# A change to a kernel

A Trainium2 kernel in raw Bass. Each change is traced through the code before it is run; then its result is given, and at the end why.

## The inputs

From the reference program:

~~~python
kernel_name = 'mk_conv_seq_d2_conv_nchw96_r4_8a7427'
~~~

The reference program's inputs, by name, type and shape:

~~~text
x: float32 [32, 24, 56, 56]
L0_conv_conv_w: float32 [24, 1, 7, 7]
L0_conv_conv_b: float32 [24]
L0_conv_ln_g: float32 [24]
L0_conv_ln_b: float32 [24]
L0_conv_w1: float32 [24, 96]
L0_conv_b1: float32 [96]
L0_conv_w2: float32 [96, 24]
L0_conv_b2: float32 [24]
L0_conv_layer_scale: float32 [24, 1, 1]
L1_conv_fc1_w: float32 [24, 24]
L1_conv_fc1_b: float32 [24]
L1_conv_fc1_s: float32 [24]
L1_conv_fc1_t: float32 [24]
L1_conv_ew: float32 [48, 48]
L1_conv_eb: float32 [48]
L1_conv_es: float32 [48]
L1_conv_et: float32 [48]
L1_conv_fc2_w: float32 [24, 48]
L1_conv_fc2_b: float32 [24]
L1_conv_fc2_s: float32 [24]
L1_conv_fc2_t: float32 [24]
~~~

## The kernel

This version passes the check below.

~~~python
import concourse.bass as bass
import concourse.mybir as mybir
from contextlib import ExitStack
B, C, HW = 32, 24, 56
F = 4 * C
O = 2 * C
KS = 7
PAD = KS // 2
WS = 8
NN = WS * WS
NB = 8
IMG = HW * HW
CHAN = C * IMG
G = 4
Q = B // (2 * G)
SR = WS
L = SR * HW
NS = HW // SR
NI = Q * NS
NSTEP = 2 * NI
WX = HW // WS
NBLK = 4
LB = L // NBLK
NU = NI * WX
GR = 64 + O
W2 = HW // 2
NSH = (KS + 1) // 2
NCB = 4
ICH = B // 2
KC = 64 + HW
ZL = 2 * HW - 1
NEG = -16384.0
NY = 3
AHEAD = 4
NX = 3
COLS = {}
_at = 0
for _name, _n in (("center", 128), ("mean4", G), ("norm4", G), ("ident", 128), ("negi", NN), ("row_j", 1),
                  ("keep", 1), ("one", 1), ("side", 2),
                  ("w1", F), ("w2", 32), ("ls_row", 32), ("ln_g", 1), ("ln_b", 1), ("b1", 1), ("b2", 1), ("ls", 1),
                  ("conv_b", C),
                  ("fc1", 128), ("s1", 1), ("b1f", 1), ("t1", 1),
                  ("edge_p", G * O), ("edge_a", O), ("edge_b", O), ("edge_t", O), ("es_row", O),
                  ("fc2", 64), ("s2_row", 64), ("s2", 1), ("b2f", 1), ("t2", 1)):
    COLS[_name] = (_at, _n)
    _at += _n
NCOL = _at
def build(nc, x, zfilt, params, out):
    F32, BF, U16 = mybir.dt.float32, mybir.dt.bfloat16, mybir.dt.uint16
    ALU, ACT = mybir.AluOpType, mybir.ActivationFunctionType
    ctx = ExitStack()
    with ctx:
        def sb(name, shape, dt=F32):
            return ctx.enter_context(nc.sbuf_tensor(name, shape, dt))
        def sem(name):
            return ctx.enter_context(nc.semaphore(name))
        def at_least(eng, s, count):
            if isinstance(count, int) and count <= 0:
                return
            eng.wait_ge(s, count)
        conv_d = nc.dram_tensor("conv_d", (C, 2, HW, B, W2), F32, kind="Internal").ap()
        x1_d = nc.dram_tensor("x1_d", (NI, G, 2 * C, L), F32, kind="Internal").ap()
        idx_d = nc.dram_tensor("idx_d", (2 * WX, 2, NN, 2, 2 * NB), U16, kind="Internal").ap()
        par = sb("par", [128, NCOL])
        def P(name):
            a, n = COLS[name]
            return par[:, a:a + n]
        toep = [sb(f"toep{i}", [KC, NSH, KC]) for i in range(NCB)]
        xrows = sb("xrows", [128, NCB, B, HW + 2 * PAD])
        xrow = [xrows[:, i, :, :] for i in range(NCB)]
        flat = xrows[:, :, :, :].rearrange("p n b w -> p (n b w)")
        NBUF = 4
        NH = 4
        ht = sb("ht", [128, NBUF, L])
        xt = sb("xt", [128, NBUF, L])
        x1o = sb("x1o", [128, NBUF, L])
        sq = sb("sq", [128, L])
        hcs = sb("hcs", [128, NBUF, L])
        ve = sb("ve", [LB, NBLK * G])
        rs = sb("rs", [LB, NBLK * G])
        rse = sb("rse", [LB, 2, NBLK, G, 32])
        cvo = [t[0:KC, 2 * i:2 * i + 2, :].rearrange("p a l -> p (a l)") for t in (x1o, hcs) for i in range(2)]
        hn = sb("hn", [128, 2, L])
        gl = flat[0:F, 0:2 * G * L].rearrange("p (k g l) -> p k g l", k=2, g=G)
        hr = flat[:, 2 * G * L:(2 * G + 2 * NH) * L].rearrange("p (a l) -> p a l", l=L)
        w1g = sb("w1g", [128, F])
        w2s = sb("w2s", [F, 32])
        b1s = sb("b1s", [F, 1])
        b2s = sb("b2s", [128, 1])
        mhalf = sb("mhalf", [128, WX * G])
        c1 = sb("c1", [128, 1])
        wp = sb("wp", [128, G, O])
        wq = sb("wq", [128, O])
        ws = sb("ws", [128, O])
        f2 = sb("f2", [128, 2, 64])
        c2 = sb("c2", [128, 1])
        identb = sb("identb", [128, 128], BF)
        nidentb = sb("nidentb", [128, 128], BF)
        negb = sb("negb", [128, G, NN], BF)
        x1t = ht[:, :, :].rearrange("p (b u) l -> p b u l", b=2)
        x1r = xt[:, :, :].rearrange("p (b u) l -> p b u l", b=2)
        outs = x1o[:, :, :].rearrange("p (b u) l -> p b u l", b=2)
        yb = sb("yb", [128, NY, WX, 2, NN])
        xc = sb("xc", [128, WX, 2, NN])
        xa = sb("xa", [128, 2, WX, 2, 2, NN])
        rnt = sb("rnt", [128, WX, 2, NN])
        xs = sb("xs", [128, 2, WX, 2, NN])
        sq2 = sb("sq2", [128, 2 * L])
        nv = sb("nv", [128, WX * G])
        hsq = sb("hsq", [128, WX * G])
        rn = sb("rn", [128, WX * G])
        rne = sb("rne", [128, WX, G, 32])
        t8 = sb("t8", [128, 2, G, NB])
        idx = sb("idx", [128, NX, G, NB], U16)
        idxb = sb("idxb", [128, NX, NN, G, NB], U16)
        onehot = sb("onehot", [128, 2, NN, G, NB], BF)
        pb = sb("pb", [128, 3, 3, G, O], BF)
        pf = sb("pf", [128, 2, G * O])
        rest = sb("rest", [128, G * O])
        gel = sb("gel", [GR, 2, G, NN, NB])
        top = sb("top", [GR, 2, G, NN])
        og = sb("og", [GR, 2, G, WX, NN])
        bank = ctx.enter_context(nc.psum_tensor("bank", [128, 8, 512], F32))
        par_in, zeroed, mhalf_set = sem("par_in"), sem("zeroed"), sem("mhalf_set")
        ready, lnb_dot, edge_set = sem("ready"), sem("lnb_dot"), sem("edge_set")
        conv_in = [sem(f"conv_in{i}") for i in range(NCB)]
        conv_dup, conv_zeroed, toep_zeroed = sem("conv_dup"), sem("conv_zeroed"), sem("toep_zeroed")
        conv_mm = sem("conv_mm")
        conv_evac_a, conv_evac_v = sem("conv_evac_a"), sem("conv_evac_v")
        conv_out = [sem(f"conv_out{i}") for i in range(NCB)]
        h_in = [sem(f"h_in{i}") for i in range(NH)]
        x_in = [sem(f"x_in{i}") for i in range(2)]
        x1_out = [sem(f"x1_out{i}") for i in range(2)]
        ctr_d, var_d, mm1_d, mm2_d = sem("ctr_d"), sem("var_d"), sem("mm1_d"), sem("mm2_d")
        sq_d, gelu_d, ve_d, pow_d, hn_d, x1_dn = (sem("sq_d"), sem("gelu_d"), sem("ve_d"), sem("pow_d"), sem("hn_d"),
                                                  sem("x1_dn"))
        hcs_d, rse_d, rb_d = sem("hcs_d"), sem("rse_d"), sem("rb_d")
        s = {}
        for name in ("fc1_mm", "y_done", "ysq_done", "norm_mm", "nv_done", "rn_done", "hrn_done", "rne_done", "rn_mm", "rnt_done",
                     "xa_done", "xs_done", "dist_mm", "p_mm", "hi_done", "pf_done", "rest_done", "mid_done", "lo_done",
                     "t8_done", "idx_done", "onehot_done", "gat_mm", "self_mm", "selfg_done", "gel_done", "top_done",
                     "og_done", "fc2_mm", "fin_done"):
            s[name] = sem("g_" + name)
        x1t_in = [sem(f"x1t_in{i}") for i in range(2)]
        x1r_in = [sem(f"x1r_in{i}") for i in range(2)]
        final_out = [sem(f"final_out{i}") for i in range(2)]
        idx_out = sem("idx_out")
        idx_in = [sem(f"idx_in{i}") for i in range(NX)]
        CL = ICH * W2
        EARLY = (0, 2)
        EB = (0, 1, 5, 6)
        DB = 2
        MA, MB = 7, 4
        block = ctx.enter_context(nc.Block())
        @block.sync
        def _(sp):
            def load_channel(c, b):
                sp.dma_start(xrow[b][0:HW, :, PAD:PAD + HW], x[:, c, :, :].rearrange("b h w -> h b w")
                             ).then_inc(conv_in[b], 16)
                for pi, po, s0, kx0 in ((0, 0, 0, 0), (1, 1, 0, 0), (1, 0, 0, 1), (0, 1, 1, 1)):
                    src = zfilt[c, kx0:KS, 0:HW]
                    n = (KS - kx0 + 1) // 2
                    band = bass.AP(tensor=src.tensor, offset=src.offset, ap=[[1, HW], [2 * ZL, n], [1, HW]])
                    sp.dma_start(toep[b][64 * pi:64 * pi + HW, s0:s0 + n, 64 * po:64 * po + HW], band
                                 ).then_inc(conv_in[b], 16)
            def store_channel(c, b):
                sp.wait_ge(conv_evac_a, c + 1)
                sp.wait_ge(conv_evac_v, c + 1)
                for p in range(2):
                    sp.dma_start(conv_d[c, p, :, :, :].rearrange("h b v -> h (b v)"), cvo[b][64 * p:64 * p + HW, :]
                                 ).then_inc(conv_out[b], 16)
            for b in range(NCB):
                sp.wait_ge(conv_zeroed, b + 1)
                sp.wait_ge(toep_zeroed, b + 1)
                load_channel(b, b)
                if b == 1:
                    sp.dma_start(par[:, :], params).then_inc(par_in, 16)
            with sp.Fori(0, C // NCB - 1) as j:
                for b in range(NCB):
                    sp.wait_ge(conv_mm, NCB * j + (b + 1))
                    load_channel(NCB * j + (NCB + b), b)
                    store_channel(NCB * j + b, b)
            for b in range(NCB):
                store_channel(C - NCB + b, b)
            for b in range(NCB):
                sp.wait_ge(conv_out[b], 32 * (C // NCB))
            sp.wait_ge(zeroed, 1)
            def load_h(i, b):
                q, st = i // NS, i % NS
                at_least(sp, ctr_d, 2 * (i - (NH - 1)))
                for g in range(G):
                    sp.dma_start(hr[32 * g:32 * g + C, 2 * b:2 * b + 2, :].rearrange("c a l -> c (a l)").rearrange(
                                     "c (p h w) -> c p h w", p=2, w=2 * W2),
                                 conv_d[:, :, bass.ds((NS - 1) * SR - SR * st, SR), bass.ds(8 * q + 2 * g, 2), :].rearrange(
                                     "c p h u v -> c p h (u v)")).then_inc(h_in[b], 16)
            def load_x(i, b):
                q, st = i // NS, i % NS
                at_least(sp, x1_dn, 2 * (i - 1))
                for g in range(G):
                    sp.dma_start(xt[32 * g:32 * g + C, 2 * b:2 * b + 2, :],
                                 x[bass.ds(8 * q + 2 * g, 2), :, bass.ts(st, SR), :].rearrange("u c h w -> c u (h w)")
                                 ).then_inc(x_in[b], 16)
            def store_x1(i, b):
                sp.wait_ge(x1_dn, 2 * (i + 1))
                for g in range(G):
                    sp.dma_start(x1_d[i, g, :, :].rearrange("(u c) l -> c u l", u=2),
                                 x1o[32 * g:32 * g + C, 2 * b:2 * b + 2, :]).then_inc(x1_out[b], 16)
            for b in range(2):
                load_h(b, b)
            for b in range(2):
                load_x(b, b)
            for b in range(2, NH):
                load_h(b, b)
            with sp.Fori(0, NI // NH - 1) as j:
                for b in range(NH):
                    load_h(NH * j + (b + NH), b)
                    store_x1(NH * j + b, b % 2)
                    load_x(NH * j + (b + 2), b % 2)
            for b in range(2):
                store_x1(NI - 4 + b, b)
                load_x(NI - 2 + b, b)
            def load_iter(i, b):
                at_least(sp, s["fc1_mm"], 2 * (i - 1))
                for g in range(G):
                    sp.dma_start(x1t[32 * g:32 * g + C, b, :, :],
                                 x1_d[i, g, :, :].rearrange("(u c) l -> c u l", u=2)).then_inc(x1t_in[b], 16)
            def load_res(i, b):
                at_least(sp, s["fin_done"], 2 * (i - 1))
                for p in range(2):
                    sp.dma_start(x1r[64 * p:64 * p + 2 * C, b, :, :], x1_d[i, p:G:2, :, :].rearrange("a c l -> c a l")
                                 ).then_inc(x1r_in[b], 16)
            def store_iter(i, b):
                q, st = i // NS, i % NS
                sp.wait_ge(s["fin_done"], 2 * (i + 1))
                for p in range(2):
                    for u in range(2):
                        dst = out[bass.ds(8 * q + (2 * p + u), 2, 4), :, bass.ts(st, SR), :]
                        sp.dma_start(dst.rearrange("a c h w -> c a (h w)"), outs[64 * p + C * u:64 * p + C * u + C, b, :, :]
                                     ).then_inc(final_out[b], 16)
            def pass_idx(m):
                k, r = m % NX, m % (2 * WX)
                sp.wait_ge(s["idx_done"], G * (m + 1))
                for p in range(2):
                    sp.dma_start(idx_d[r, :, :, p, :].rearrange("u i e -> i u e"),
                                 idx[NN * p:NN * p + NN, k, :, :].rearrange("p (u t) e -> p u (t e)", u=2)
                                 ).then_inc(idx_out, 16)
                sp.wait_ge(idx_out, 32 * (m + 1))
                for h in range(2):
                    half = idx_d[r, h, :, :, :]
                    spread = bass.AP(tensor=half.tensor, offset=half.offset, ap=[[0, NN], [1, NN * G * NB]])
                    sp.dma_start(idxb[NN * h:NN * h + NN, k, :, :, :].rearrange("p i s k -> p (i s k)"), spread
                                 ).then_inc(idx_in[k], 16)
            for b in range(2):
                sp.wait_ge(x1_out[b], 16 * G * (NI // 2 - 1))
                load_iter(b, b)
                store_x1(NI - 2 + b, b)
            for b in range(2):
                load_res(b, b)
            for b in range(2):
                sp.wait_ge(x1_out[b], 16 * G * (NI // 2))
            def sp_slot(n):
                i, wx = divmod(n, WX)
                if wx == 0 and i + 3 < NI:
                    load_iter(i + 3, (i + 3) % 2)
                if wx == 3 and i >= 1:
                    store_iter(i - 1, (i - 1) % 2)
                    if i + 1 < NI:
                        load_res(i + 1, (i + 1) % 2)
                if n + AHEAD < NU:
                    pass_idx(n + AHEAD)
            load_iter(2, 0)
            for n in range(AHEAD):
                pass_idx(n)
            for n in range(NU):
                sp_slot(n)
            store_iter(NI - 1, 1)
            for b in range(2):
                sp.wait_ge(final_out[b], 64 * (NI // 2))
        @block.gpsimd
        def _(pool):
            for b in range(NCB):
                nc.gpsimd.memset(xrow[b][:, :, :], 0.0).then_inc(conv_zeroed, 1)
            nc.gpsimd.memset(mhalf[:, :], -0.5).then_inc(mhalf_set, 1)
            nc.gpsimd.memset(rse[:, :, :, :, :], 0.0)
            nc.gpsimd.memset(rne[:, :, :, :], 1.0)
            for t in (ht, xt):
                last = nc.gpsimd.memset(t[:, :, :], 0.0)
            last.then_inc(zeroed, 1)
            pool.wait_ge(mhalf_set, 1)
            def inv_std(m):
                pool.wait_ge(ve_d, m + 1)
                at_least(pool, rse_d, m)
                nc.gpsimd.tensor_tensor(rs[:, :], ve[:, :], mhalf[0:LB, 0:NBLK * G], ALU.pow).then_inc(pow_d, 1)
            inv_std(0)
            with pool.Fori(1, NSTEP) as m:
                inv_std(m)
            def inv_norm(i):
                pool.wait_ge(s["nv_done"], i + 1)
                at_least(pool, s["rne_done"], i)
                nc.gpsimd.tensor_tensor(rn[:, :], nv[:, :], mhalf[:, :], ALU.pow).then_inc(s["rn_done"], 1)
            def scale_y(i, k):
                lo, hi = ((0, 4), (4, WX))[k]
                pool.wait_ge(s["rnt_done"], 2 * i + (k + 1))
                at_least(pool, s["xs_done"], 6 * (i - 1) + 3 * (k + 1))
                y = i % NY
                nc.gpsimd.tensor_tensor(xc[:, lo:hi, :, :].rearrange("p w u i -> p (w u i)"),
                                        rnt[:, lo:hi, :, :].rearrange("p w u i -> p (w u i)"),
                                        yb[:, y, lo:hi, :, :].rearrange("p w u i -> p (w u i)"), ALU.mult
                                        ).then_inc(s["xa_done"], 1)
            def split(m):
                part = pb[:, m % 3, :, :, :].rearrange("p t g o -> p t (g o)")
                pool.wait_ge(s["pf_done"], m + 1)
                at_least(pool, s["lo_done"], m)
                nc.gpsimd.tensor_tensor(rest[:, :], pf[:, m % 2, :], part[:, 0, :], ALU.subtract).then_inc(s["rest_done"], 1)
                pool.wait_ge(s["rest_done"], m + 1)
                nc.gpsimd.tensor_copy(part[:, 1, :], rest[:, :]).then_inc(s["mid_done"], 1)
                pool.wait_ge(s["mid_done"], m + 1)
                nc.gpsimd.tensor_tensor(part[:, 2, :], rest[:, :], part[:, 1, :], ALU.subtract).then_inc(s["lo_done"], 1)
            def pool_slot(n):
                i, wx = divmod(n, WX)
                if 0 <= n + 2 < NU:
                    split(n + 2)
                if wx == 5 and i + 2 < NI:
                    inv_norm(i + 2)
                if wx == 0 and i + 1 < NI:
                    scale_y(i + 1, 0)
                if wx == 1 and i + 1 < NI:
                    scale_y(i + 1, 1)
            inv_norm(0)
            for k in range(2):
                scale_y(0, k)
            for n in range(-2, NU):
                pool_slot(n)
        @block.scalar
        def _(act):
            act.wait_ge(par_in, 16)
            def conv_leave(j, b):
                act.wait_ge(conv_mm, NCB * j + (b + 1))
                at_least(act, conv_out[b], 32 * j)
                nc.scalar.activation(cvo[b][:, 0:CL], bank[0:KC, 2 * b, 0:CL], ACT.Identity,
                                     bias=P("conv_b")[0:KC, bass.ds(NCB * j + b, 1)], scale=1.0
                                     ).then_inc(conv_evac_a, 1)
            for b in range(NCB):
                conv_leave(0, b)
            with act.Fori(1, C // NCB) as j:
                for b in range(NCB):
                    conv_leave(j, b)
            def square(m, r):
                act.wait_ge(ctr_d, m + 1)
                nc.scalar.activation(sq[:, :], bank[:, 0, 0:L], ACT.Square).then_inc(sq_d, 1)
                at_least(act, hn_d, m - NBUF + 1)
                nc.scalar.copy(hcs[:, r % NBUF, :], bank[:, 0, 0:L]).then_inc(hcs_d, 1)
            def gelu(m, r):
                at_least(act, mm2_d, m - 1)
                for g in range(G):
                    act.wait_ge(mm1_d, G * m + (g + 1))
                    nc.scalar.activation(gl[:, r % 2, g, :], bank[0:F, 3 + g, 0:L], ACT.Gelu, bias=b1s[:, 0:1],
                                         scale=1.0).then_inc(gelu_d, 1)
            act.wait_ge(ready, 1)
            act.wait_ge(zeroed, 1)
            for m in range(3):
                square(m, m)
            for m in range(NBUF):
                square(m + 3, m + 3)
                gelu(m, m)
            with act.Fori(1, NSTEP // NBUF - 1) as j:
                for r in range(NBUF):
                    square(NBUF * j + (r + 3), r + 3)
                    gelu(NBUF * j + r, r)
            def make_y(i, u, where):
                act.wait_ge(s["fc1_mm"], 2 * i + (u + 1))
                nc.scalar.activation(yb[:, i % NY, :, u, :], bank[:, where, 0:L].rearrange("p (w i) -> p w i", w=WX),
                                     ACT.Identity, bias=c1[:, 0:1],
                                     scale=P("s1")).then_inc(s["y_done"], 1)
            def square_y(i):
                act.wait_ge(s["y_done"], 2 * (i + 1))
                nc.scalar.activation(sq2[:, :], yb[:, i % NY, :, :, :].rearrange("p w u i -> p (w u i)"), ACT.Square
                                     ).then_inc(s["ysq_done"], 1)
            def take_norm(i, k, where):
                lo, hi = ((0, 4), (4, WX))[k]
                act.wait_ge(s["rn_mm"], 2 * i + (k + 1))
                nc.scalar.copy(rnt[:, lo:hi, :, :].rearrange("p w u i -> p (w u i)"),
                               bank[:, where, 0:(hi - lo) * 2 * NN]).then_inc(s["rnt_done"], 1)
            def stationary(i, k):
                lo, hi = ((0, 4), (4, WX))[k]
                act.wait_ge(s["xa_done"], 2 * i + (k + 1))
                nc.scalar.activation(xs[:, i % 2, lo:hi, :, :].rearrange("p w u i -> p (w u i)"),
                                     xc[:, lo:hi, :, :].rearrange("p w u i -> p (w u i)"), ACT.Identity,
                                     bias=P("one"), scale=P("keep")).then_inc(s["xs_done"], 1)
            def one_side(i, k, t):
                lo, hi = ((0, 4), (4, WX))[k]
                act.wait_ge(s["xa_done"], 2 * i + (k + 1))
                nc.scalar.activation(xa[:, i % 2, lo:hi, :, t, :].rearrange("p w u i -> p (w u) i"),
                                     xc[:, lo:hi, :, :].rearrange("p w u i -> p (w u) i"), ACT.Copy,
                                     scale=P("side")[:, t:t + 1]).then_inc(s["xs_done"], 1)
            def self_gelu(i, x):
                act.wait_ge(s["self_mm"], G * i + (x + 1))
                nc.scalar.activation(og[:, i % 2, x, :, :].rearrange("p w i -> p (w i)"),
                                     bank[0:GR, (MA, MB)[x % 2], 0:L], ACT.Gelu).then_inc(s["selfg_done"], 1)
            def leave_p(m):
                act.wait_ge(s["p_mm"], m + 1)
                nc.scalar.copy(pb[:, m % 3, 0, :, :].rearrange("p g o -> p (g o)"), bank[:, 3, 0:G * O]
                               ).then_inc(s["hi_done"], 1)
                at_least(act, s["lo_done"], m - 1)
                act.wait_ge(s["hi_done"], m + 1)
                nc.scalar.copy(pf[:, m % 2, :], bank[:, 3, 0:G * O]).then_inc(s["pf_done"], 1)
            def edge_gelu(n, k, t):
                act.wait_ge(s["gat_mm"], G * n + (t + 1))
                if t == 0:
                    at_least(act, s["top_done"], n - 1)
                nc.scalar.activation(gel[:, k, t, :, :].rearrange("p i k -> p (i k)"), bank[0:GR, EB[t], :], ACT.Gelu
                                     ).then_inc(s["gel_done"], 1)
            def act_slot(n):
                i, wx = divmod(n, WX)
                k = n % 2
                gather = n >= 0
                if gather:
                    for t in range(G):
                        edge_gelu(n, k, t)
                if 0 <= n + 2 < NU:
                    leave_p(n + 2)
                if wx == 0 and i + 1 < NI:
                    take_norm(i + 1, 0, MA)
                if wx == 0 and i + 2 < NI:
                    make_y(i + 2, 0, MB)
                if wx == 1 and i + 1 < NI:
                    take_norm(i + 1, 1, MA)
                    stationary(i + 1, 0)
                if wx == 2 and i + 1 < NI:
                    one_side(i + 1, 0, 0)
                    one_side(i + 1, 0, 1)
                if wx == 3 and i >= 0 and i + 2 < NI:
                    make_y(i + 2, 1, MA)
                if wx == 3 and i + 1 < NI:
                    stationary(i + 1, 1)
                if wx == 4 and i + 2 < NI:
                    square_y(i + 2)
                if wx == 4 and i + 1 < NI:
                    self_gelu(i + 1, 0)
                if wx == 5 and i + 1 < NI:
                    self_gelu(i + 1, 1)
                    one_side(i + 1, 1, 0)
                    one_side(i + 1, 1, 1)
                if wx == 6 and i + 1 < NI:
                    self_gelu(i + 1, 2)
                    self_gelu(i + 1, 3)
            for m in range(NSTEP - NBUF, NSTEP):
                if m + 3 < NSTEP:
                    square(m + 3, m + 3)
                gelu(m, m)
                if m == NSTEP - 3:
                    for u in range(2):
                        make_y(0, u, EARLY[u])
                    square_y(0)
            for k in range(2):
                take_norm(0, k, EARLY[k])
            stationary(0, 0)
            one_side(0, 0, 0)
            one_side(0, 0, 1)
            make_y(1, 0, MB)
            make_y(1, 1, MA)
            for n in range(-AHEAD, NU):
                act_slot(n)
        @block.vector
        def _(dve):
            for b in range(NCB):
                nc.vector.memset(toep[b][:, :, :], 0.0).then_inc(toep_zeroed, 1)
            nc.vector.memset(bank[:, 0:7, L:512], 0.0)
            def duplicate(j, b):
                dve.wait_ge(conv_in[b], 80 * (j + 1))
                nc.vector.tensor_copy(xrow[b][64:64 + HW, :, 0:HW + 2 * PAD - 1], xrow[b][0:HW, :, 1:HW + 2 * PAD]
                                      ).then_inc(conv_dup, 1)
            def conv_leave(j, b):
                dve.wait_ge(conv_mm, NCB * j + (b + 1))
                at_least(dve, conv_out[b], 32 * j)
                nc.vector.tensor_scalar(cvo[b][:, CL:2 * CL], bank[0:KC, 2 * b + 1, 0:CL],
                                        P("conv_b")[0:KC, bass.ds(NCB * j + b, 1)], None, ALU.add
                                        ).then_inc(conv_evac_v, 1)
            for b in range(NCB):
                duplicate(0, b)
            dve.wait_ge(par_in, 16)
            conv_leave(0, 0)
            def conv_round(j):
                for b in range(NCB):
                    duplicate(j, b)
                    if b < NCB - 1:
                        conv_leave(j - 1, b + 1)
                    else:
                        conv_leave(j, 0)
            conv_round(1)
            with dve.Fori(2, C // NCB) as j:
                conv_round(j)
            for b in range(1, NCB):
                conv_leave(C // NCB - 1, b)
            dve.wait_ge(lnb_dot, 1)
            nc.vector.tensor_tensor(b1s[:, :], bank[0:F, 6, 0:1], P("b1")[0:F, :], ALU.add)
            nc.vector.tensor_scalar(w1g[:, :], P("w1"), P("ln_g"), None, ALU.mult)
            nc.vector.tensor_tensor(w2s[:, :], P("w2")[0:F, :], P("ls_row")[0:F, :], ALU.mult)
            nc.vector.tensor_tensor(b2s[:, :], P("b2"), P("ls"), ALU.mult)
            nc.vector.scalar_tensor_tensor(c1[:, :], P("b1f"), P("s1"), P("t1"), ALU.mult, ALU.add)
            esb = P("es_row").unsqueeze(1).broadcast_to([128, G, O])
            nc.vector.tensor_tensor(wp[:, :, :], P("edge_p").rearrange("p (s o) -> p s o", o=O), esb, ALU.mult)
            nc.vector.tensor_tensor(wq[:, :], P("edge_a"), P("edge_b"), ALU.subtract)
            nc.vector.tensor_tensor(ws[:, :], P("edge_a"), P("es_row"), ALU.mult).then_inc(edge_set, 1)
            dve.wait_ge(edge_set, 1)
            nc.vector.tensor_tensor(wq[:, :], wq[:, :], P("es_row"), ALU.mult)
            nc.vector.tensor_tensor(ws[:, :], ws[:, :], P("edge_t"), ALU.add).then_inc(edge_set, 1)
            dve.wait_ge(edge_set, 2)
            nc.vector.tensor_tensor(wq[:, :], wq[:, :], P("edge_t"), ALU.add)
            nc.vector.tensor_tensor(f2[:, 0, :], P("fc2"), P("s2_row"), ALU.mult)
            for k in range(2):
                nc.vector.tensor_tensor(f2[:, 1, C * k:C * (k + 1)], P("fc2")[:, C * (1 - k):C * (2 - k)],
                                        P("s2_row")[:, C * (1 - k):C * (2 - k)], ALU.mult)
            nc.vector.tensor_tensor(f2[:, 1, 2 * C:64], P("fc2")[:, 2 * C:64], P("s2_row")[:, 2 * C:64], ALU.mult)
            nc.vector.scalar_tensor_tensor(c2[:, :], P("b2f"), P("s2"), P("t2"), ALU.mult, ALU.add)
            nc.vector.tensor_copy(identb[:, :], P("ident"))
            nc.vector.tensor_scalar(nidentb[:, :], P("ident"), -1.0, None, ALU.mult)
            nc.vector.tensor_copy(negb[:, :, :], P("negi").unsqueeze(1).broadcast_to([128, G, NN])).then_inc(ready, 1)
            dve.wait_ge(ready, 1)
            dve.wait_ge(zeroed, 1)
            def add_eps(m):
                dve.wait_ge(var_d, m + 1)
                at_least(dve, pow_d, m)
                nc.vector.tensor_scalar(ve[:, :], bank[0:LB, 2, 0:NBLK * G], 1e-5, None, ALU.add).then_inc(ve_d, 1)
            def spread_std(m, r):
                dve.wait_ge(pow_d, m + 1)
                at_least(dve, rb_d, m - 1)
                nc.vector.tensor_copy(rse[:, r % 2, :, :, 0:C].rearrange("p k g c -> p (k g) c"),
                                      rs[:, :].unsqueeze(2).broadcast_to([LB, NBLK * G, C])).then_inc(rse_d, 1)
            def normalise(m, r):
                dve.wait_ge(rb_d, m + 1)
                dve.wait_ge(hcs_d, m + 1)
                at_least(dve, mm1_d, G * (m - 1))
                nc.vector.tensor_tensor(hn[:, r % 2, :], bank[:, 1, 0:L], hcs[:, r % NBUF, :], ALU.mult
                                        ).then_inc(hn_d, 1)
            def residual(m, r, old):
                dve.wait_ge(mm2_d, m + 1)
                dve.wait_ge(x_in[r % NBUF // 2], 16 * G * (old + 1))
                at_least(dve, x1_out[r % NBUF // 2], 16 * G * old)
                nc.vector.scalar_tensor_tensor(x1o[:, r % NBUF, :], bank[:, 7, 0:L], b2s[:, 0:1],
                                               xt[:, r % NBUF, :], ALU.add, ALU.add).then_inc(x1_dn, 1)
            def mlp_slot(m, r, old, first=False):
                end = NSTEP if isinstance(m, int) else 1 << 30
                now = m if isinstance(m, int) else 0
                if now + 1 < end:
                    normalise(m + 1, r + 1)
                if not first:
                    residual(m - 1, (r - 1) % NBUF, old)
                if now + 2 < end:
                    spread_std(m + 2, r)
                if now + 3 < end:
                    add_eps(m + 3)
            add_eps(0)
            spread_std(0, 0)
            add_eps(1)
            spread_std(1, 1)
            normalise(0, 0)
            add_eps(2)
            for m in range(NBUF):
                mlp_slot(m, m, 0, first=m == 0)
            mlp_slot(NBUF, 0, 0)
            with dve.Fori(1, NSTEP // NBUF - 1) as j:
                for r in range(1, NBUF + 1):
                    mlp_slot(NBUF * j + r, r, j)
            def norms(i, bk=MA):
                dve.wait_ge(s["norm_mm"], i + 1)
                at_least(dve, s["rn_done"], i)
                nc.vector.tensor_scalar(nv[:, :], bank[:, bk, 0:WX * G], 1e-24, None, ALU.max)
                nc.vector.tensor_scalar(hsq[:, :], bank[:, bk, 0:WX * G], -0.5, None, ALU.mult).then_inc(s["nv_done"], 1)
            def spread_norm(i):
                dve.wait_ge(s["rn_done"], i + 1)
                at_least(dve, s["rn_mm"], 2 * i)
                nc.vector.tensor_tensor(hsq[:, :], hsq[:, :], rn[:, :], ALU.mult).then_inc(s["hrn_done"], 1)
                nc.vector.tensor_copy(rne[:, :, :, 0:C].rearrange("p w g c -> p (w g) c"),
                                      rn[:, :].unsqueeze(2).broadcast_to([128, WX * G, C]))
                dve.wait_ge(s["hrn_done"], i + 1)
                nc.vector.tensor_tensor(rne[:, :, :, C].rearrange("p w g -> p (w g)"), hsq[:, :], rn[:, :], ALU.mult
                                        ).then_inc(s["rne_done"], 1)
            def dist_of(t):
                return bank[:, DB, NN * t:NN * t + NN]
            def top8(m):
                for t in range(G):
                    nc.vector.max(t8[:, m % 2, t, :], dist_of(t)).then_inc(s["t8_done"], 1)
            def find8(m):
                for t in range(G):
                    nc.vector.max_index(idx[:, m % NX, t, :], t8[:, m % 2, t, :], dist_of(t)).then_inc(s["idx_done"], 1)
            def make_onehot(m):
                dve.wait_ge(idx_in[m % NX], 32 * (m // NX + 1))
                nc.vector.tensor_scalar(onehot[:, m % 2, :, :, :].rearrange("p i s k -> p (i s k)"),
                                        idxb[:, m % NX, :, :, :].rearrange("p i s k -> p (i s k)"), P("row_j"), None,
                                        ALU.is_equal).then_inc(s["onehot_done"], 1)
            def reduce(n, k):
                dve.wait_ge(s["gel_done"], G * (n + 1))
                nc.vector.tensor_reduce(top[:, k, :, :], gel[:, k, :, :, :], axis=mybir.AxisListType.X, op=ALU.max
                                        ).then_inc(s["top_done"], 1)
            def with_self(n, k, i, wx, b):
                dve.wait_ge(s["top_done"], n + 1)
                if wx == 0:
                    dve.wait_ge(s["selfg_done"], G * (i + 1))
                here = og[:, b, :, wx, :]
                nc.vector.tensor_tensor(here, here, top[:, k, :, :], ALU.max).then_inc(s["og_done"], 1)
            def final(i, b, old, a):
                dve.wait_ge(s["fc2_mm"], 2 * (2 * i + (a + 1)))
                if a == 0:
                    dve.wait_ge(x1r_in[b], 32 * (old + 1))
                    at_least(dve, final_out[b], 64 * old)
                nc.vector.scalar_tensor_tensor(outs[:, b, a, :], bank[:, MB, 0:L], c2[:, 0:1], x1r[:, b, a, :],
                                               ALU.add, ALU.add).then_inc(s["fin_done"], 1)
            def dve_slot(n):
                i, wx = divmod(n, WX)
                k = n % 2
                if n >= 1:
                    reduce(n - 1, 1 - k)
                if wx == 5 and i + 2 < NI:
                    norms(i + 2)
                if wx == 2 and i >= 1:
                    final(i - 1, (i - 1) % 2, (i - 1) // 2, 0)
                if wx == 3 and i >= 1:
                    final(i - 1, (i - 1) % 2, (i - 1) // 2, 1)
                if -1 <= n < NU - 1:
                    make_onehot(n + 1)
                if n >= 1:
                    with_self(n - 1, 1 - k, (n - 1) // WX, (n - 1) % WX, (n - 1) // WX % 2)
                if wx == 6 and i + 2 < NI:
                    spread_norm(i + 2)
                if n + AHEAD < NU:
                    dve.wait_ge(s["dist_mm"], n + AHEAD + 1)
                    top8(n + AHEAD)
                    dve.wait_ge(s["t8_done"], G * (n + AHEAD + 1))
                    find8(n + AHEAD)
            for m in range(NSTEP - NBUF + 1, NSTEP):
                mlp_slot(m, m % NBUF, (m - 1) // NBUF)
                if m == NSTEP - 2:
                    norms(0, EARLY[0])
            spread_norm(0)
            residual(NSTEP - 1, NBUF - 1, NSTEP // NBUF - 1)
            for n in range(-AHEAD, 0):
                dve_slot(n)
            for b in range(2):
                dve.wait_ge(x1_out[b], 16 * G * (NI // 2))
            for n in range(NU):
                dve_slot(n)
            reduce(NU - 1, (NU - 1) % 2)
            with_self(NU - 1, (NU - 1) % 2, NI - 1, WX - 1, (NI - 1) % 2)
            for a in range(2):
                final(NI - 1, (NI - 1) % 2, (NI - 1) // 2, a)
        @block.tensor
        def _(pe):
            mm = nc.tensor.matmul
            def conv_channel(j, b):
                pe.wait_ge(conv_dup, NCB * j + (b + 1))
                at_least(pe, conv_evac_a, NCB * j + (b - NCB + 1))
                at_least(pe, conv_evac_v, NCB * j + (b - NCB + 1))
                for sh in range(NSH):
                    for ch in range(2):
                        last = mm(bank[0:KC, 2 * b + ch, 0:CL].rearrange("p (b v) -> p b v", v=W2), toep[b][:, sh, :],
                                  xrow[b][0:KC, ICH * ch:ICH * (ch + 1), 2 * sh:2 * sh + HW - 1:2],
                                  start=sh == 0, stop=sh == NSH - 1)
                last.then_inc(conv_mm, 1)
            for b in range(NCB):
                conv_channel(0, b)
            with pe.Fori(1, C // NCB) as j:
                for b in range(NCB):
                    conv_channel(j, b)
            pe.wait_ge(par_in, 16)
            pe.wait_ge(conv_evac_v, C)
            pe.wait_ge(conv_evac_a, C)
            mm(bank[0:F, 6, 0:1], P("w1")[0:C, :], P("ln_b")[0:C, :], start=True, stop=True).then_inc(lnb_dot, 1)
            pe.wait_ge(ready, 1)
            pe.wait_ge(zeroed, 1)
            def centre(m, r, old):
                b = r // 2 % NH
                pe.wait_ge(h_in[b], 16 * G * (old + 1))
                at_least(pe, hcs_d, m)
                mm(bank[:, 0, 0:L].rearrange("c (h v p) -> c h v p", p=2, v=W2), P("center"),
                   hr[:, 2 * b:2 * b + 2, :].rearrange("c a l -> c (a l)").rearrange(
                       "c (p h u v) -> c u h v p", p=2, u=2, v=W2)[:, r % 2, ::-1, :, :], start=True, stop=True
                   ).then_inc(ctr_d, 1)
            def variance(m):
                pe.wait_ge(sq_d, m + 1)
                at_least(pe, ve_d, m)
                for k in range(NBLK):
                    last = mm(bank[0:LB, 2, G * k:G * k + G], sq[:, LB * k:LB * k + LB], P("mean4"), start=True, stop=True)
                last.then_inc(var_d, 1)
            def turn_std(m, r):
                pe.wait_ge(rse_d, m + 1)
                at_least(pe, hn_d, m)
                for k in range(NBLK):
                    last = mm(bank[:, 1, LB * k:LB * k + LB], rse[:, r % 2, k, :, :].rearrange("p g c -> p (g c)"),
                              P("ident")[0:LB, 0:LB], start=True, stop=True)
                last.then_inc(rb_d, 1)
            def expand(m, r):
                pe.wait_ge(hn_d, m + 1)
                for g in range(G):
                    at_least(pe, gelu_d, G * (m - 1) + (g + 1))
                    mm(bank[0:F, 3 + g, 0:L], w1g[32 * g:32 * g + C, :], hn[32 * g:32 * g + C, r % 2, :], start=True,
                       stop=True).then_inc(mm1_d, 1)
            def contract(m, r):
                at_least(pe, x1_dn, m)
                pe.wait_ge(gelu_d, G * (m + 1))
                for g in range(G):
                    last = mm(bank[32 * g:32 * g + 32, 7, 0:L], w2s[:, :], gl[:, r % 2, g, :], start=True, stop=True)
                last.then_inc(mm2_d, 1)
            def mlp_slot(m, r, j, first=False):
                end = NSTEP if isinstance(m, int) else 1 << 30
                now = m if isinstance(m, int) else 0
                expand(m, r)
                if now + 1 < end:
                    turn_std(m + 1, r + 1)
                if not first:
                    contract(m - 1, r - 1)
                if now + 3 < end:
                    variance(m + 3)
                if now + 4 < end:
                    centre(m + 4, r + 4, j + (r + 4) // (2 * NH))
            for m in range(3):
                centre(m, m, 0)
                variance(m)
            turn_std(0, 0)
            centre(3, 3, 0)
            for m in range(2 * NH):
                mlp_slot(m, m, 0, first=m == 0)
            with pe.Fori(1, NSTEP // (2 * NH) - 1) as j:
                for r in range(2 * NH):
                    mlp_slot(2 * NH * j + r, r, j)
            def fc1(i, u, where):
                if u == 0:
                    pe.wait_ge(x1t_in[i % 2], 64 * (i // 2 + 1))
                    at_least(pe, s["selfg_done"], G * (i - 1))
                else:
                    at_least(pe, s["rnt_done"], 2 * i)
                mm(bank[:, where, 0:L].rearrange("p (w r c) -> p w r c", w=WX, c=WS), P("fc1"),
                   x1t[:, i % 2, u, :].rearrange("p (r w c) -> p w r c", w=WX, c=WS), start=True, stop=True
                   ).then_inc(s["fc1_mm"], 1)
            def norm(i, where):
                pe.wait_ge(s["ysq_done"], i + 1)
                at_least(pe, s["selfg_done"], G * (i - 1) + 1)
                for w in range(WX):
                    last = mm(bank[:, where, G * w:G * w + G], sq2[:, 128 * w:128 * w + 128], P("norm4"), start=True,
                              stop=True)
                last.then_inc(s["norm_mm"], 1)
            def turn_norm(i, k, where):
                if k == 0:
                    pe.wait_ge(s["rne_done"], i + 1)
                    at_least(pe, s["selfg_done"], G * i)
                elif where == MA:
                    pe.wait_ge(s["rnt_done"], 2 * i + 1)
                lo, hi = ((0, 4), (4, WX))[k]
                for w in range(lo, hi):
                    last = mm(bank[:, where, 128 * (w - lo):128 * (w - lo) + 128],
                              rne[:, w, :, :].rearrange("p g c -> p (g c)"), P("ident"), start=True, stop=True)
                last.then_inc(s["rn_mm"], 1)
            def self_terms(i, q):
                if q == 0:
                    pe.wait_ge(s["y_done"], min(2 * (i + 2), 2 * NI))
                    pe.wait_ge(s["rnt_done"], 2 * (i + 1))
                    at_least(pe, s["fin_done"], 2 * (i - 1))
                else:
                    pe.wait_ge(s["nv_done"], min(i + 2, NI))
                    pe.wait_ge(s["selfg_done"], G * i + 2)
                for u in range(2):
                    for x in (2 * q, 2 * q + 1):
                        h = u ^ (x % 2)
                        last = mm(bank[64 * h:64 * h + O, (MA, MB)[x % 2], 0:L], ws[32 * x:32 * x + C + 1, :],
                                  yb[32 * x:32 * x + C + 1, i % NY, :, u, :], start=True, stop=True)
                        if u == 1:
                            last.then_inc(s["self_mm"], 1)
            def fc2(i, a):
                if a == 0:
                    pe.wait_ge(s["og_done"], WX * (i + 1))
                    pe.wait_ge(s["y_done"], min(2 * (i + 3) + 1, 2 * NI))
                    pe.wait_ge(s["selfg_done"], G * min(i + 2, NI))
                else:
                    pe.wait_ge(s["fin_done"], 2 * i + 1)
                for p in range(2):
                    mm(bank[64 * p:64 * p + 64, MB, 0:L], f2[0:GR, p, :],
                       og[:, i % 2, 2 * a + p, :, :].rearrange("p w (r c) -> p r w c", c=WS), start=True, stop=True
                       ).then_inc(s["fc2_mm"], 1)
            def dist(m, i, b, wx):
                if wx == 0:
                    pe.wait_ge(s["xs_done"], 6 * i + 3)
                if wx == 4:
                    pe.wait_ge(s["xs_done"], 6 * i + 6)
                at_least(pe, s["idx_done"], G * m)
                mm(bank[:, DB, 0:G * NN], identb[:, :], negb[:, :, :].rearrange("p t i -> p (t i)"), start=True, stop=False,
                   skip_group_check=True)
                for u in range(2):
                    for p in range(2):
                        last = mm(bank[64 * p:64 * p + NN, DB, 2 * NN * u:2 * NN * u + 2 * NN],
                                  xs[64 * p:64 * p + 64, b, wx, u, :],
                                  xa[64 * p:64 * p + 64, b, wx, u, :, :].rearrange("p t i -> p (t i)"),
                                  start=False, stop=True, skip_group_check=True)
                last.then_inc(s["dist_mm"], 1)
            def project(m, i, b, wx):
                if wx == 0:
                    pe.wait_ge(s["y_done"], 2 * (i + 1))
                at_least(pe, s["pf_done"], m)
                mm(bank[:, 3, 0:G * O], yb[:, b, wx, :, :].rearrange("p u i -> p (u i)"),
                   wp[:, :, :].rearrange("p g o -> p (g o)"), start=True, stop=False, skip_group_check=True
                   ).then_inc(s["p_mm"], 1)
            def node(n, b, wx):
                at_least(pe, s["gel_done"], G * n)
                for u in range(2):
                    for g in range(G):
                        h = u ^ (g % 2)
                        mm(bank[64 * h:64 * h + O, EB[g], :], wq[32 * g:32 * g + C + 1, :],
                           yb[32 * g:32 * g + C + 1, b, wx, u, :].unsqueeze(2).broadcast_to([C + 1, NN, NB]),
                           start=True, stop=False, skip_group_check=True)
            def gather(n, k, a):
                if a == 0:
                    pe.wait_ge(s["lo_done"], n + 1)
                    pe.wait_ge(s["onehot_done"], n + 1)
                for part in range(3):
                    for g in (2 * a, 2 * a + 1):
                        for u in range(2):
                            h = u ^ (g % 2)
                            last = mm(bank[64 * h:64 * h + O, EB[g], :], pb[64 * u:64 * u + NN, n % 3, part, g, :],
                                      onehot[64 * u:64 * u + NN, k, :, g, :], start=False, stop=part == 2,
                                      skip_group_check=True)
                        if part == 2:
                            last.then_inc(s["gat_mm"], 1)
            def pe_slot(n):
                i, wx = divmod(n, WX)
                k = n % 2
                i2, wx2 = divmod(n + 2, WX)
                i3, wx3 = divmod(n + AHEAD, WX)
                gath, ahead2, aheadx = n >= 0, 0 <= n + 2 < NU, n + AHEAD < NU
                if gath:
                    node(n, i % NY, wx)
                if gath:
                    gather(n, k, 0)
                    gather(n, k, 1)
                if wx == 0 and i + 1 < NI:
                    turn_norm(i + 1, 0, MA)
                if wx == 1 and i + 1 < NI:
                    turn_norm(i + 1, 1, MA)
                if wx == 5 and i + 2 < NI:
                    norm(i + 2, MA)
                if aheadx:
                    dist(n + AHEAD, i3, i3 % 2, wx3)
                if ahead2:
                    project(n + 2, i2, i2 % NY, wx2)
                if wx == 0 and i + 2 < NI:
                    fc1(i + 2, 0, MB)
                if wx == 1 and i >= 1:
                    fc2(i - 1, 0)
                if wx == 2 and i >= 1:
                    fc2(i - 1, 1)
                if wx == 3 and i >= 0 and i + 2 < NI:
                    fc1(i + 2, 1, MA)
                if wx == 4 and i + 1 < NI:
                    self_terms(i + 1, 0)
                if wx == 6 and i + 1 < NI:
                    self_terms(i + 1, 1)
            for m in range(NSTEP - 2 * NH, NSTEP):
                mlp_slot(m, m % (2 * NH), m // (2 * NH))
                if m == NSTEP - 3:
                    pe.wait_ge(hcs_d, NSTEP)
                    pe.wait_ge(ve_d, NSTEP)
                    for u in range(2):
                        fc1(0, u, EARLY[u])
                if m == NSTEP - 2:
                    norm(0, EARLY[0])
            contract(NSTEP - 1, NSTEP - 1)
            for k in range(2):
                turn_norm(0, k, EARLY[k])
            fc1(1, 0, MB)
            pe.wait_ge(x1_dn, NSTEP)
            fc1(1, 1, MA)
            for n in range(-AHEAD, NU):
                pe_slot(n)
            for a in range(2):
                fc2(NI - 1, a)
def kernel(**inputs):
    import numpy as np
    import concourse.bacc as bacc
    from concourse import mybir as mb
    from concourse.bass_utils import run_bass_kernel_spmd
    a = {k: np.asarray(v) for k, v in inputs.items()}
    par = np.zeros((128, NCOL), np.float32)
    def P(name):
        at, n = COLS[name]
        return par[:, at:at + n]
    for g in range(G):
        r = slice(32 * g, 32 * g + C)
        P("center")[r, r] = np.eye(C) - 1.0 / C
        P("mean4")[r, g] = 1.0 / C
        P("norm4")[r, g] = 1.0
    P("ident")[:] = np.eye(128)
    for u in range(2):
        r = slice(NN * u, NN * u + NN)
        P("negi")[r] = NEG * np.eye(NN)
        P("row_j")[r, 0] = np.arange(NN)
    w1, w2 = a["L0_conv_w1"], a["L0_conv_w2"]
    fc1, ew, fc2 = a["L1_conv_fc1_w"], a["L1_conv_ew"], a["L1_conv_fc2_w"]
    for g in range(G):
        r = slice(32 * g, 32 * g + C)
        P("w1")[r] = w1
        for name, v in (("ln_g", "L0_conv_ln_g"), ("ln_b", "L0_conv_ln_b"), ("b2", "L0_conv_b2"),
                        ("ls", "L0_conv_layer_scale"), ("s1", "L1_conv_fc1_s"), ("b1f", "L1_conv_fc1_b"),
                        ("t1", "L1_conv_fc1_t")):
            P(name)[r, 0] = a[v].reshape(C)
        P("t1")[32 * g + C, 0] = 1.0
        P("fc1")[r, r] = fc1.T
        e = 32 * g + C
        at_g = g * O
        P("edge_p")[r, at_g:at_g + O] = ew[:, C:].T
        P("edge_a")[r], P("edge_b")[r] = ew[:, :C].T, ew[:, C:].T
        P("edge_a")[e], P("edge_t")[e] = a["L1_conv_eb"], a["L1_conv_et"]
        P("keep")[r, 0], P("one")[e, 0] = 1.0, 1.0
        P("side")[32 * g:32 * g + 32, g % 2] = 1.0
    P("w2")[0:F, 0:C] = w2
    P("b1")[0:F, 0] = a["L0_conv_b1"]
    P("ls_row")[:, 0:C] = a["L0_conv_layer_scale"].reshape(1, C)
    P("conv_b")[:] = a["L0_conv_conv_b"].reshape(1, C)
    P("es_row")[:] = a["L1_conv_es"].reshape(1, O)
    for k in range(2):
        r = slice(64 * k, 64 * k + O)
        P("fc2")[r, C * k:C * (k + 1)] = fc2.T
        P("s2_row")[:, C * k:C * (k + 1)] = a["L1_conv_fc2_s"].reshape(1, C)
        for h in range(2):
            r = slice(64 * h + C * k, 64 * h + C * (k + 1))
            for name, v in (("s2", "L1_conv_fc2_s"), ("b2f", "L1_conv_fc2_b"), ("t2", "L1_conv_fc2_t")):
                P(name)[r, 0] = a[v]
    z = np.zeros((C, KS, ZL), np.float32)
    z[:, :, HW - 1 - PAD:HW + PAD] = a["L0_conv_conv_w"].reshape(C, KS, KS).transpose(0, 2, 1)
    nc = bacc.Bacc("TRN2", target_bir_lowering=False, num_devices=1)
    arrays = {"x": np.ascontiguousarray(a["x"]), "zfilt": z, "params": par}
    args = [nc.dram_tensor("in_" + n, v.shape, mb.dt.float32, kind="ExternalInput").ap() for n, v in arrays.items()]
    args.append(nc.dram_tensor("out0", (B, C, HW, HW), mb.dt.float32, kind="ExternalOutput").ap())
    build(nc, *args)
    res = run_bass_kernel_spmd(nc, [{"in_" + n: v for n, v in arrays.items()}], core_ids=[0])
    return res.results[0]["out0"]
~~~

## The check

Each version is built for the chip and then run in the instruction-level simulator with its race detector on. The run must end, and the outputs must be finite and agree with the reference within bounds. A version can fail by a data race, a semaphore race, a deadlock, NaN or inf, wrong values, a read of memory that it has not written, or a refusal by the build. The simulator fills memory that was never written with NaN and refuses most reads of bytes that still belong to an earlier tile. The race detector takes semaphore waits and drains, with what follows from them, as order. Queue order serves between TensorE's matmuls and transposes, except in the row-tile case below; on another engine it does not order a compute instruction's write after an earlier compute instruction's read, whatever the distance. It also counts as data races, when nothing orders them, two engines on one PSUM bank and 32-partition quadrant, reads included; two matmuls from different row tiles of one tiling mode into one bank and quadrant; and two Pool instructions in which different Q7 cores both read or both write the same 16 partitions, the cores being counted from each operand's start partition. A wait on an engine's compute instruction covers its earlier compute instructions. Most reads of SBUF or PSUM bytes last written under another tensor's name are refused, padding included.

## Change 1, to the kernel above

~~~diff
--- before.py
+++ after.py
@@ -144,7 +144,7 @@
         x1t_in = [sem(f"x1t_in{i}") for i in range(2)]
         x1r_in = [sem(f"x1r_in{i}") for i in range(2)]
         final_out = [sem(f"final_out{i}") for i in range(2)]
-        idx_out = sem("idx_out")
+        idx_out = [sem(f"idx_out{i}") for i in range(AHEAD)]
         idx_in = [sem(f"idx_in{i}") for i in range(NX)]
         CL = ICH * W2
         EARLY = (0, 2)
@@ -237,19 +237,12 @@
                         dst = out[bass.ds(8 * q + (2 * p + u), 2, 4), :, bass.ts(st, SR), :]
                         sp.dma_start(dst.rearrange("a c h w -> c a (h w)"), outs[64 * p + C * u:64 * p + C * u + C, b, :, :]
                                      ).then_inc(final_out[b], 16)
-            def pass_idx(m):
-                k, r = m % NX, m % (2 * WX)
+            def send_idx(m):
                 sp.wait_ge(s["idx_done"], G * (m + 1))
                 for p in range(2):
-                    sp.dma_start(idx_d[r, :, :, p, :].rearrange("u i e -> i u e"),
-                                 idx[NN * p:NN * p + NN, k, :, :].rearrange("p (u t) e -> p u (t e)", u=2)
-                                 ).then_inc(idx_out, 16)
-                sp.wait_ge(idx_out, 32 * (m + 1))
-                for h in range(2):
-                    half = idx_d[r, h, :, :, :]
-                    spread = bass.AP(tensor=half.tensor, offset=half.offset, ap=[[0, NN], [1, NN * G * NB]])
-                    sp.dma_start(idxb[NN * h:NN * h + NN, k, :, :, :].rearrange("p i s k -> p (i s k)"), spread
-                                 ).then_inc(idx_in[k], 16)
+                    sp.dma_start(idx_d[m % (2 * WX), :, :, p, :].rearrange("u i e -> i u e"),
+                                 idx[NN * p:NN * p + NN, m % NX, :, :].rearrange("p (u t) e -> p u (t e)", u=2)
+                                 ).then_inc(idx_out[m % AHEAD], 16)
             for b in range(2):
                 sp.wait_ge(x1_out[b], 16 * G * (NI // 2 - 1))
                 load_iter(b, b)
@@ -267,10 +260,10 @@
                     if i + 1 < NI:
                         load_res(i + 1, (i + 1) % 2)
                 if n + AHEAD < NU:
-                    pass_idx(n + AHEAD)
+                    send_idx(n + AHEAD)
             load_iter(2, 0)
             for n in range(AHEAD):
-                pass_idx(n)
+                send_idx(n)
             for n in range(NU):
                 sp_slot(n)
             store_iter(NI - 1, 1)
@@ -316,8 +309,17 @@
                 nc.gpsimd.tensor_copy(part[:, 1, :], rest[:, :]).then_inc(s["mid_done"], 1)
                 pool.wait_ge(s["mid_done"], m + 1)
                 nc.gpsimd.tensor_tensor(part[:, 2, :], rest[:, :], part[:, 1, :], ALU.subtract).then_inc(s["lo_done"], 1)
+            def spread_idx(m):
+                pool.wait_ge(idx_out[m % AHEAD], 32 * (m // AHEAD + 1))
+                for h in range(2):
+                    half = idx_d[m % (2 * WX), h, :, :, :]
+                    spread = bass.AP(tensor=half.tensor, offset=half.offset, ap=[[0, NN], [1, NN * G * NB]])
+                    nc.gpsimd.dma_start(idxb[NN * h:NN * h + NN, m % NX, :, :, :].rearrange("p i s k -> p (i s k)"), spread
+                                 ).then_inc(idx_in[m % NX], 16)
             def pool_slot(n):
                 i, wx = divmod(n, WX)
+                if n + AHEAD < NU:
+                    spread_idx(n + AHEAD)
                 if 0 <= n + 2 < NU:
                     split(n + 2)
                 if wx == 5 and i + 2 < NI:
@@ -329,7 +331,7 @@
             inv_norm(0)
             for k in range(2):
                 scale_y(0, k)
-            for n in range(-2, NU):
+            for n in range(-AHEAD, NU):
                 pool_slot(n)
         @block.scalar
         def _(act):
~~~

### Trace

**Step 1. The diff, in order.**
- Semaphores: `idx_out` becomes four semaphores, indexed `m % AHEAD`, AHEAD = 4.
- SP: `pass_idx` becomes `send_idx`. It keeps the `idx_done` wait and the two stores idx -> idx_d. The wait on `idx_out` and the two spread DMAs idx_d -> idxb are gone.
- SP slots and prologue call `send_idx`.
- Pool: new `spread_idx(m)` waits `idx_out[m % 4] >= 32*(m//4+1)`, then issues the two spreads and increments `idx_in[m % 3]`.
- `pool_slot(n)` begins with `spread_idx(n+4)`, and the loop starts at -4 instead of -2.

**Step 2. Build rules for the moved DMAs.** The spread has the same source AP `[[0, 64], [1, 2048]]` and the same uint16 destination of 64 rows by 2048. It is a plain copy without cast or transpose, between DRAM and SBUF, and the Trainium skill's DMA page allows plain DMAs from the GpSimd queue. Each row is one contiguous 4096-byte run, so descriptors are few. Three more semaphores bring the total to about 85, against the 256 on the core, of which some are reserved. No SBUF tensor changes. A search of the printed code finds no remaining use of `idx_out` as a scalar.

**Step 3. Is idx_d complete when the spread reads it?** Send m adds 16 twice to `idx_out[m%4]`. m = 0: Pool waits 32. m = 4: 64 on semaphore 0. m = 195: semaphore 3, 195//4 = 48, so 32*49 = 1568. Values of m with m%4 = 3 up to 195 number 49, so the total is exact. Full increments mean the data landed.

**Step 4. Can send m+4 fill the wait for send m?** SP no longer stalls, so this needs a chain. `send_idx(m+4)` waits `idx_done >= 4*(m+5)`, which comes from `find8(m+4)` in `dve_slot(m)`. In that slot `make_onehot(m+1)` comes first and waits `idx_in[(m+1)%3]`. That count comes from spread m+1, which Pool issues after passing its wait for send m. For m = 0: find8(4) in slot 0 follows onehot(1), whose spread Pool issues in slot -3, after slot -4 passed `idx_out[0] >= 32`. The increments of m+4 therefore follow the wait.

**Step 5. The same question for idx_in.** Spreads m and m+3 share a semaphore. Spread m+3 needs send m+3, hence find8(m+3) in `dve_slot(m-1)`, which follows `make_onehot(m)` and its wait. m = 0: slot -1 runs onehot(0) and then find8(3). Counts are 32*(m//3+1), two DMAs each, all from Pool now. The wait for m is passed before m+3 can add.

**Step 6. Overwrite of idx.** find8(m+3) writes slot m%3, which send m reads by DMA. SP formerly waited for that read. The deciding order is now: Pool waits `idx_out` for m, issues spread m, `idx_in` reaches its count, DVE passes onehot(m), then find8(m+3). The store's completion lies inside that chain. For m = 0, 1, 2 there is no earlier user.

**Step 7. Overwrite of idxb and idx_d.** Spread m+3 writes idxb[m%3], read by onehot(m). find8(m+3) follows onehot(m) on DVE; a wait on find8's increment covers the earlier DVE instruction, and SP passes it on through the send's `idx_out` to Pool. For idx_d, send m+14 reuses row m%14. It needs find8(m+14), after DVE waited for idx_in of m+11 and of everything earlier, m included, so the read of row m is over.

**Step 8. Deadlock at the start.** Pool runs inv_norm(0) and scale_y(0, 0..1) first. These feed xs_done for dist(0) and need nothing from the idx path. `pool_slot(-4)` has (i, wx) = (-1, 3) and `pool_slot(-3)` has (-1, 4), so only the spreads run. spread(0) needs find8(0) in `dve_slot(-4)`, which needs dist(0) in `pe_slot(-4)`, which needs xs_done >= 3. ACT issues stationary(0,0) and two one_side calls before its slots. In slot -2, spread(2) precedes split(0) and inv_norm(1). find8(2) in `dve_slot(-2)` follows norms(1), which needs norm(1) in `pe_slot(-2)`, which needs square_y(1) in `act_slot(-3)`. Nothing there needs split(0) or inv_norm(1). DVE's spread_norm(1), which does need inv_norm(1), is in slot -1.

**Step 9. Deadlock in the middle.** Pool slot n now blocks until `dve_slot(n)` ends with find8(n+4). Does that reach anything Pool issues later in slot n?
- `dve_slot(n)`: reduce(n-1) needs gather(n-1), hence split(n-1) in pool slot n-3. make_onehot(n+1) needs the spread of pool slot n-3. At wx = 6 spread_norm(i+2) needs inv_norm(i+2) from pool slot wx = 5, one slot back.
- `final` at wx = 2 and 3 needs fc2, gated by og_done from DVE wx = 0 and y_done from ACT wx = 0.
- dist(n+4) in `pe_slot(n)` follows gather(n), which needs lo_done n+1 from pool slot n-2. At wx = 0, turn_norm needs rne_done from the previous DVE wx = 6. At wx = 1 it needs rnt_done from ACT wx = 0.
- dist with wx3 = 0 runs at wx = 3 and needs xs_done from ACT wx = 1, 2, so scale_y in pool wx = 0. wx3 = 4 runs at the next wx = 0 and needs ACT wx = 3, 5, so scale_y in pool wx = 1.
- ACT `leave_p(n+2)` needs lo_done n+1, again pool slot n-2. stationary(i+1, 0) at ACT wx = 1 needs pool wx = 0, which waits only for DVE wx = 0 and take_norm at ACT wx = 0.

Every edge into Pool points to an earlier slot, so no cycle forms.

**Step 10. SP in the middle.** Before `send_idx(n+4)`, `store_iter(i-1)` at wx = 3 waits fin_done 2i. final(i-1, 1) stands earlier than find8 in the same DVE slot. load_iter(i+3) at wx = 0 needs fc1_mm 2(i+2), from PE wx = 3 before. SP cannot hold the send back for ever.

**Step 11. End.** Spread and send share the bound n+4 < 196, so the last is m = 195 at n = 191. onehot(195) waits for 32*66 on idx_in[0]; m%3 = 0 gives 66 values. No DMA is left unwaited.

**Step 12. Weighing.** The riskiest access is find8(m+3) over idx[m%3] while send m may read it, with SP's wait removed. `dve.wait_ge(idx_in[m % NX], 32 * (m // NX + 1))` closes it through Pool's wait on `idx_out`. The next risk is Pool blocking ahead of split and inv_norm, which step 9 clears. The values computed are unchanged. The forecast is that the version passes.

Verdict before the run: it passes the check (chance of passing: 90 in 100).

### Result

The version passed the check. It also gave the right result on a Trainium2 chip.

## Why change 1 passed

A near version failed with a semaphore race:

~~~text
SemaphoreRace: Pool (I-1749) waits for semaphore $177 idx_out >= 32, which can be met by SP (I-784) (incremented it to 16), SP (I-785) (incremented it to 32) and also by SP (I-785) (incremented it to 32), SP (I-787) (incremented it to 48): on hardware the wait may pass after either.
~~~

From that version to this one:

~~~diff
--- before.py
+++ after.py
@@ -145,5 +145,5 @@
         x1r_in = [sem(f"x1r_in{i}") for i in range(2)]
         final_out = [sem(f"final_out{i}") for i in range(2)]
-        idx_out = sem("idx_out")
+        idx_out = [sem(f"idx_out{i}") for i in range(AHEAD)]
         idx_in = [sem(f"idx_in{i}") for i in range(NX)]
         CL = ICH * W2
@@ -243,5 +243,5 @@
                     sp.dma_start(idx_d[m % (2 * WX), :, :, p, :].rearrange("u i e -> i u e"),
                                  idx[NN * p:NN * p + NN, m % NX, :, :].rearrange("p (u t) e -> p u (t e)", u=2)
-                                 ).then_inc(idx_out, 16)
+                                 ).then_inc(idx_out[m % AHEAD], 16)
             for b in range(2):
                 sp.wait_ge(x1_out[b], 16 * G * (NI // 2 - 1))
@@ -311,5 +311,5 @@
                 nc.gpsimd.tensor_tensor(part[:, 2, :], rest[:, :], part[:, 1, :], ALU.subtract).then_inc(s["lo_done"], 1)
             def spread_idx(m):
-                pool.wait_ge(idx_out, 32 * (m + 1))
+                pool.wait_ge(idx_out[m % AHEAD], 32 * (m // AHEAD + 1))
                 for h in range(2):
                     half = idx_d[m % (2 * WX), h, :, :, :]
~~~

The easiest break was the completion count. `send_idx` no longer makes SP wait for its stores, so stores of send m and send m+1 can be in flight together. The near version kept one `idx_out` and `pool.wait_ge(idx_out, 32 * (m + 1))`. Its run reports that the wait for 32 can be met by I-784 and I-785, or also with I-787, which comes after them on SP. I-787 is likely a store of send 1. The Trainium skill's DMA page states the rule: two DMAs in flight on one semaphore can fill each other's count, since each engine adds its part separately, so Pool could read a row of `idx_d` that had not fully landed.

Here `.then_inc(idx_out[m % AHEAD], 16)` separates neighbouring sends, and `pool.wait_ge(idx_out[m % AHEAD], 32 * (m // AHEAD + 1))` counts only sends four apart. Send m+4 waits on `idx_done`, so on find8(m+4) in `dve_slot(m)`. That slot runs `make_onehot(m + 1)` first, whose `idx_in` wait needs spread m+1, which Pool issues after its wait for send m. No increment of send m+4 can therefore meet that wait. The `idx_in` wait of `make_onehot(m)`, earlier in `dve_slot(m - 1)` than find8(m+3), orders find8(m+3) after the store that reads `idx[m % NX]`.

The trace in hindsight. The forecast was right. Step 4 decided it: the chain from send m+4 back to Pool's wait for send m is what the single semaphore lacked between sends 0 and 1. Step 6 gave the other real risk, the reuse of `idx`, and step 12 its line. Step 9 has false words. It says pool wx = 0 "waits only for DVE wx = 0 and take_norm at ACT wx = 0"; before `scale_y(i + 1, 0)`, that slot also runs `split(n + 2)`, which waits for `pf_done` from `leave_p(n + 2)` at ACT wx = 0, and `scale_y` itself waits for `xs_done` 6i+3. Both come from ACT work that stands before its wx = 1 `stationary`, so no cycle arises. The pass and the correct chip result settle the deadlock doubt for this build. No step rested on a left-out line.

To carry over. When a DMA's wait moves from its issuing queue to another engine, check whether the next DMA can now be in flight on the same semaphore. With rotating semaphores, trace the wait chain that keeps the next user of each one behind the earlier wait, or behind the increments which that wait counts.
